# A change to a kernel

A Trainium2 kernel in raw Bass. Each change is traced through the code before it is run; then its result is given, and at the end why.

## The kernel

This version passes the check below. Parts that the changes do not touch are left out, as marked.

~~~python
import itertools
from contextlib import ExitStack
import concourse.bass as bass
from concourse import mybir
F32 = mybir.dt.float32
F32R = mybir.dt.float32r
BF16 = mybir.dt.bfloat16
I32 = mybir.dt.int32
ALU = mybir.AluOpType
ACT = mybir.ActivationFunctionType
AX = mybir.AxisListType
P = 128
# ... lines 13 to 22 left out
class FfnSems:
    def __init__(self, sem, tag):
        self.stat = sem(tag + "stat")
        self.var_done = sem(tag + "var_done")
        self.rstd_done = sem(tag + "rstd_done")
        self.shift_done = sem(tag + "shift_done")
# ... lines 29 to 35 left out
        self.sig_done = sem(tag + "sig_done")
# ... lines 37 to 44 left out
        self.wT_done = sem(tag + "wT_done")
# ... lines 46 to 54 left out
        self.res_done = sem(tag + "res_done")
class AttentionSems:
    def __init__(self, sem):
# ... lines 58 to 63 stand in the diff
        self.zlo_done = sem("a_zlo_done")
        self.q_done = sem("a_q_done")
        self.qhi_done = sem("a_qhi_done")
        self.qlo_done = sem("a_qlo_done")
# ... lines 68 to 79 stand in the diff
    E, I, _ = W1.shape
    NT = B * S // P
    TG = 4
    GT = TG * P
    NG = NT // TG
    F = E * I + Ws1.shape[0]
    NCH = F // P
    NC = E * I // P
    QT = S // P
    EG = E // N_GRP
    UN = 2
    AHEAD = 4
    HB = 3
    RING = 6
# ... lines 94 to 99 stand in the diff
    out_v = out.rearrange("b (t p) d -> p (b t) d", p=P)
    scratch = nc.dram_tensor("scratch", [2, NG, E, GT], F32, kind="Internal").ap()
    with ExitStack() as ctx:
        def sb(name, shape, dt=F32):
            return ctx.enter_context(nc.sbuf_tensor(name, shape, dt))
        def sem(name):
            return ctx.enter_context(nc.semaphore(name))
        x_sb = sb("x_sb", [P, NT + PADT, D])
        w_raw = sb("w_raw", [P, 2 * NCH * P])
# ... lines 109 to 122 left out
        vw = sb("vw", [P, D])
        bias_bc = sb("bias_bc", [P, E])
        ident = sb("ident", [P, P])
# ... lines 126 to 134 left out
        rstd, wroot = roots[:, 0:TG], roots[:, TG:2 * TG]
# ... lines 136 to 141 stand in the diff
        x_hi = sb("x_hi", [P, UN, GT], F32R)
        x_lo = sb("x_lo", [P, UN, GT], F32R)
# ... lines 144 to 159 left out
        wb = sb("wb", [P, UN, NC, GT])
        s_sb = sb("s_sb", [P, RING, GT])
        shared = sb("shared", [P, PR * S])
        shared_r = sb("shared_r", [P, 2 * RING * GT], F32R)
# ... lines 164 to 166 left out
        oT = sb("oT", [P, GT])
        zn = sb("zn", [P, UN, QT, D])
# ... lines 169 to 171 left out
        q_lo = [x_lo[:].rearrange("p u n -> p (u n)"), shared_r[:, S:2 * S]]
        nmax = sb("nmax", [P, UN, QT])
        rsum = sb("rsum", [P, UN, QT])
# ... lines 175 to 183 stand in the diff
        tr_ps = psum[:, 5, :]
        lg_ps = psum[:, 6, 0:P]
# ... lines 186 to 192 stand in the diff
                ends = itertools.accumulate((TG * E,) * 5 + (TG * N_GRP,) * 2 + (E, 2 * TG, TG))
                cut = [home[:, a:b] for a, b in itertools.pairwise((0, *ends))]
# ... lines 195 to 199 left out
                self.bias = cut[7]
# ... lines 201 to 207 stand in the diff
        x_in = [sem(f"x_in{g}") for g in range(4)]
# ... lines 209 to 215 left out
        FF = [FfnSems(sem, "f0_"), FfnSems(sem, "f1_")]
        AT = AttentionSems(sem)
        def wait(eng, s, value):
            if not (isinstance(value, int) and value <= 0):
                eng.wait_ge(s, value)
        def nothing(step):
# ... lines 222 to 224 left out
        def _(sp):
# ... lines 226 to 232 left out
            for g in range(2, 4):
                sp.dma_start(x_sb[:, TG * g:TG * (g + 1), :], x_v[:, TG * g:TG * (g + 1), :]).then_inc(x_in[g], 16)
            sp.dma_start(x_sb[:, 4 * TG:NT, :], x_v[:, 4 * TG:NT, :]).then_inc(x_rest, 16)
            sp.dma_start(qk_raw[:, 0, :], Qw).then_inc(small_in, 16)
            sp.dma_start(qk_raw[:, 1, :], Kw).then_inc(small_in, 16)
# ... lines 238 to 253 stand in the diff
                        cs = slice(half * NC // 2, (half + 1) * NC // 2)
                        for e in range(P // I):
                            src = scratch[phase, bass.ds(n, 1)].rearrange("n (c e) t -> (n e) c t", e=P // I)[e:e + 1, cs, :]
                            sp.dma_start(wb[e * I:(e + 1) * I, u, cs], src.broadcast_to([I, NC // 2, GT])).then_inc(F.w_loaded[u][half], 16)
# ... lines 258 to 276 stand in the diff
        def _(pool):
            nc.gpsimd.memset(ident[:], 0.0).then_inc(self_done, 1)
# ... lines 279 to 285 left out
            nc.gpsimd.memset(x_sb[:, NT:NT + PADT, :], 0.0).then_inc(const_done, 1)
            def inv_std(S_, n, var, out_, readers):
                pool.wait_ge(S_.var_done, n + 1)
                for r, count in readers:
                    wait(pool, r, count)
# ... lines 291 to 296 stand in the diff
                    wait(pool, F.scw_done, g)
                    nc.gpsimd.tensor_tensor(wroot, wsum, neg_half[:, 0:TG], ALU.pow).then_inc(F.norm_done, 1)
# ... lines 299 to 304 left out
                def x_lo_part(g, u):
                    pool.wait_ge(F.xhi_done, g + 1)
                    nc.gpsimd.tensor_tensor(x_lo[:, u, :], x_f[:, u, :], x_hi[:, u, :].bitcast(F32),
                                            ALU.subtract).then_inc(F.xlo_done, 1)
                def inv(n):
                    inv_std(F, n, var, rstd, [(F.xn_done, n), (F.xn2_done, n)])
                def inv_and_norm_root(g):
# ... lines 312 to 316 left out
                    nc.gpsimd.tensor_tensor(roots[:], powers[:], neg_half[:, 0:2 * TG], ALU.pow).then_inc(F.rstd_done, 1)
                def start():
                    inv(0)
                    inv(1)
                    if F is FF[0]:
# ... lines 322 to 338 stand in the diff
                            j = u * NCH + c
                            if c == 1 and not last:
                                inv_and_norm_root(g)
                            if c == 6 and not last:
# ... lines 343 to 358 stand in the diff
            copy = lambda o, i, scale=1.0: nc.scalar.activation(o, i, ACT.Copy, scale=scale)
            sc.dma_start(w2_raw[:, 0:NC, :].rearrange("h c (j i) -> h (c j) i", i=I),
                         W2.rearrange("e h i -> h e i")).then_inc(w2_in, 16)
            sc.dma_start(w2_raw[:, NC, :], Ws2).then_inc(w2_in, 16)
            sc.wait_ge(const_done, 1)
            nc.scalar.activation(warm[:], neg_half[:], ACT.Sigmoid)
            def normalise(F, g, t):
                if t == 0:
                    sc.wait_ge(F.shift_done, g + 1)
                    wait(sc, F.xnT_done, g)
                ins = nc.scalar.activation(xn[:, t, :], x_sb[:, bass.ds(g * TG + t, 1), :].rearrange("p t d -> p (t d)"),
                                           ACT.Identity, bias=shift[:, t:t + 1], scale=rstd[:, t:t + 1])
                if t == TG // 2 - 1:
                    ins.then_inc(F.xn_done, 1)
                if t == TG - 1:
                    ins.then_inc(F.xn2_done, 1)
            def ffn(F, phase):
# ... lines 376 to 391 left out
                def wT_copy(g, src):
                    sc.wait_ge(F.scwT_done, g + 1)
                    wait(sc, F.w_stored, 16 * g)
                    copy(wT[:], src[0:E * TG, 0:P]).then_inc(F.wT_done, 1)
# ... lines 396 to 435 left out
                def start(k):
                    for n in range(PREP):
                        if k == (1, 3, 9, 16)[n]:
                            first_half(n)
                        if k == (2, 4, 10, 17)[n]:
                            x_copy(n, n % UN, tr_ps)
                        if n < 3 and k == (3, 5, 11)[n]:
                            sigmoid(n, n % UN, tr_ps, by_exp=True)
# ... lines 444 to 450 stand in the diff
                    for u in range(UN):
# ... lines 452 to 470 left out
                def run(first_extra, last_extra):
# ... lines 472 to 478 left out
            def attention(close_ffn, start_ffn, lead_ffn):
                A = AT
                def z_hi_copy(b, u, half, src):
                    sc.wait_ge(A.t_done, 2 * b + half + 1)
                    copy(z_hi[:, u, half * 512:half * 512 + 512], src).then_inc(A.zhi_done, 1)
                def q_hi_copy(b, u, half, src):
# ... lines 485 to 557 stand in the diff
                flat = lambda a, k: a[:, 4 * k:4 * k + 4, :].rearrange("p c n -> p (c n)")
                if w < 2:
                    copy(flat(w1_hi, w), src).then_inc(wt_hi, 1)
# ... lines 561 to 569 left out
            def attention_matrix():
                copy(identb[:], ident[:]).then_inc(m_copied, 1)
                sc.wait_ge(m_done, 1)
                copy(m_f[:], o_ps[1][:, 0:P], scale=float(D) ** -0.5).then_inc(m_copied, 1)
                sc.wait_ge(m_copied, 2)
                copy(m_hi[:], m_f[:]).then_inc(m_hi_done, 1)
            sc.wait_ge(const_done, 4)
# ... lines 577 to 586 stand in the diff
            tt = nc.vector.tensor_tensor
            f32 = lambda ap: ap.bitcast(F32)
            v.wait_ge(const_done, 4)
            nc.vector.memset(cand[:, :, E:E + 4], ABSENT).then_inc(FF[0].stat, 1)
            nc.vector.memset(scw[:, E:, :], 0.0).then_inc(FF[0].stat, 1)
            n_const = 2
            v.wait_ge(FF[0].stat, n_const)
            def weights_lo(w):
                v.wait_ge(wt_hi, w + 1)
                src = wt_ps[w]
# ... lines 597 to 609 left out
            def norm_mean(S_, n, bn_, mv_, tiles, base):
                v.wait_ge(S_.stat, base + n * (2 * tiles) + tiles)
                carry(0)
                for t in range(tiles):
                    nc.vector.bn_aggr(mv_[:, t, :], bn_[:, t, :]).then_inc(S_.stat, 1)
            def norm_eps(S_, n, mv_, tiles, base, out_):
                v.wait_ge(S_.stat, base + (n + 1) * (2 * tiles))
                nc.vector.tensor_scalar(out_, mv_[:, 0:tiles, 1], LN_EPS, None, ALU.add).then_inc(S_.var_done, 1)
            def ffn(F, phase):
# ... lines 619 to 621 left out
                def home(g, beyond):
                    return on_sb if phase == 1 and isinstance(g, int) and g <= beyond else on_ps
# ... lines 624 to 631 left out
                def stats(g, tiles):
                    norm_stats(F, bn, g * TG, tiles)
                def mean(g):
                    wait(v, F.shift_done, g)
                    norm_mean(F, g, bn, home(g, PREP).mv, TG, base)
                    norm_eps(F, g, home(g, PREP).mv, TG, base, var)
                def normalise(g, t):
                    v.wait_ge(F.shift_done, g + 1)
                    wait(v, F.xnT_done, g)
                    ins = nc.vector.tensor_scalar(xn[:, t, :], x_sb[:, bass.ds(g * TG + t, 1), :].rearrange("p t d -> p (t d)"),
                                                  rstd[:, t:t + 1], shift[:, t:t + 1], ALU.mult, ALU.add)
                    if t == TG - 1:
                        ins.then_inc(F.xn2_done, 1)
# ... lines 645 to 652 stand in the diff
                    def after(k):
# ... lines 654 to 869 left out
            def attention(close_ffn, start_ffn, lead_ffn):
                A = AT
                def z_lo_part(b, u, half, src):
                    v.wait_ge(A.zhi_done, 2 * b + half + 1)
                    cs = slice(half * 512, half * 512 + 512)
                    tt(z_lo[:, u, cs], src, f32(z_hi[:, u, cs]), ALU.subtract).then_inc(A.zlo_done, 1)
                def q_lo_part(b, u, half, src):
                    v.wait_ge(A.qhi_done, 2 * b + half + 1)
                    cs = slice(half * 512, half * 512 + 512)
                    tt(q_lo[u][:, cs], src, f32(q_hi[u][:, cs]), ALU.subtract).then_inc(A.qlo_done, 1)
                def row_max(b, t, u):
# ... lines 881 to 908 stand in the diff
                        stats(0, 0)
                    if k == 1:
                        stats(0, 1)
# ... lines 912 to 973 stand in the diff
            opening0()
            begin_attention, run_attention, end_attention = attention(close0, start1, lead1)
            run0(nothing, begin_attention)
# ... lines 977 to 980 left out
        def _(pe):
            mm = nc.tensor.matmul
# ... lines 983 to 986 left out
            def weights_transpose(w):
                dst = wt_ps[w]
# ... lines 989 to 1004 left out
            def ffn(F, phase):
# ... lines 1006 to 1018 left out
                def w_transpose(g, dst, sigmoids=0):
                    pe.wait_ge(F.scw_done, g + 1)
                    wait(pe, F.sig_done, sigmoids)
                    wait(pe, F.wT_done, g)
                    nc.tensor.transpose(dst[:, 0:P], scw[:].rearrange("p e t -> p (e t)"), ident[:]).then_inc(F.scwT_done, 1)
# ... lines 1024 to 1046 left out
                def opening():
# ... lines 1048 to 1072 left out
                    w_transpose(1, wT_ps, sigmoids=3)
                    pe.wait_ge(m_copied, 2)
                    lead(AHEAD - 1)
# ... lines 1076 to 1082 stand in the diff
                    if k == 12:
# ... lines 1084 to 1090 stand in the diff
                    for u in range(UN):
                        g = i * UN + u
                        for c in range(NCH):
# ... lines 1094 to 1105 left out
                            if c == 7 and not last:
                                wait(pe, F.xf_done, g + PREP)
                                wait(pe, F.res_done, g)
                                xn_transpose(g + PREP, tr_ps)
# ... lines 1110 to 1117 stand in the diff
                    body(NG // UN - 1, False, True, last_extra)
                def close():
                    o_transpose(NG - 1, NG + 2)
                return opening, start, lead, run, close
# ... lines 1122 to 1131 stand in the diff
                    cs = slice(half * 512, half * 512 + 512)
                    split3(dst, m_hi[:], m_lo[:], z_hi[:, u, cs], z_lo[:, u, cs]).then_inc(A.q_done, 1)
                def score(b, t, u):
                    if t % HQ == 0:
                        pe.wait_ge(A.qlo_done, 2 * b + t // HQ + 1)
                    wait(pe, A.exp_done, QT * b + t - 1)
                    dst = sc_ps[t % 2]
                    w = (t + 1) * P
                    qs = slice(t * P, (t + 1) * P)
                    for c0 in range(0, w, 512):
                        c1 = min(c0 + 512, w)
# ... lines 1143 to 1246 stand in the diff
            opening0()
            begin_attention, run_attention, end_attention = attention(close0, start1, lead1)
            run0(nothing, begin_attention)
# ... lines 1250 to 1270 left out
~~~

## The check

Each version is built for the chip and then run in the instruction-level simulator with its race detector on. The run must end, and the outputs must be finite and agree with the reference within bounds. A version can fail by a data race, a semaphore race, a deadlock, NaN or inf, wrong values, a read of memory that it has not written, or a refusal by the build. The simulator fills memory that was never written with NaN and refuses most reads of bytes that still belong to an earlier tile.

## Change 1, to the kernel above

~~~diff
--- before.py
+++ after.py
@@ -58,6 +58,7 @@
         self.stat = sem("a_stat")
         self.var_done = sem("a_var_done")
         self.rstd_done = sem("a_rstd_done")
+        self.shift_done = sem("a_shift_done")
         self.zn_done = sem("a_zn_done")
         self.t_done = sem("a_t_done")
         self.zhi_done = sem("a_zhi_done")
@@ -68,12 +69,13 @@
         self.sc_done = sem("a_sc_done")
         self.max_done = sem("a_max_done")
         self.exp_done = sem("a_exp_done")
-        self.tp_done = sem("a_tp_done")
-        self.pT_done = sem("a_pT_done")
-        self.u_done = sem("a_u_done")
+        self.blocks_done = sem("a_blocks_done")
+        self.moved = [sem(f"a_moved{r}") for r in range(4)]
+        self.mixed = sem("a_mixed")
         self.uT_done = sem("a_uT_done")
         self.out_done = sem("a_out_done")
         self.rinv_done = sem("a_rinv_done")
+        self.scaled = sem("a_scaled")
         self.fin_done = sem("a_fin_done")
 def macaron_kernel(nc, x, Qw, Kw, Vw, Wg, bias_corr, W1, W2, Ws1, Ws2, out):
     B, S, D = x.shape
@@ -94,6 +96,10 @@
     WHOLE = (5,)
     PREP = 4
     PR = 4
+    ZHOME = (0, 2, 1, 0, 2, 1, 0, 1)
+    Q = 32
+    NQ = P // Q
+    MOVES = NQ * NQ * 16
     PADT = 3 * TG
     assert D == P and Ws1.shape[0] == P and NCH * UN % RING == 0 and NCH * UN % HB == 0 and NG % UN == 0 and PADT >= QT >= 2 * TG
     x_v = x.rearrange("b (t p) d -> p (b t) d", p=P)
@@ -136,6 +142,7 @@
         a_bn = sb("a_bn", [P, QT, 6])
         a_mv = sb("a_mv", [P, QT, 2])
         a_rstd = sb("a_rstd", [P, QT])
+        a_shift = sb("a_shift", [P, QT])
         shift = sb("shift", [P, TG])
         xn = sb("xn", [P, TG, D])
         x_f = sb("x_f", [P, UN, GT])
@@ -175,9 +182,24 @@
         rinv = sb("rinv", [P, 2, QT // 2])
         prob = shared[:].rearrange("p (r n) -> p r n", r=PR)
         HQ = QT // 2
-        pT = [w_raw[:, 0:HQ * HQ * P].rearrange("p (k q) -> p k q", k=HQ),
-              wb[:, 1].rearrange("p c n -> p (c n)")[:, 0:QT * HQ * P].rearrange("p (k q) -> p k q", k=QT)]
-        uT = s_sb[:, AHEAD:AHEAD + 2, :]
+        HP = QT // 2
+        keys = [2 * r + 2 for r in range(HP)]
+        size = [NQ * n * 2 * Q for n in keys]
+        late = sb("late", [P, size[2]])
+        s_flat = s_sb[:].rearrange("p r n -> p (r n)")
+        wb_flat = wb[:, 1].rearrange("p c n -> p (c n)")
+        r_tail = shared_r[:, 2 * S:2 * S + size[0] + size[1]].bitcast(F32)
+        sent = [s_flat[:, 0:size[0]], s_flat[:, size[0]:size[0] + size[1]], late[:], wb_flat[:, 0:size[3]]]
+        got = [r_tail[:, 0:size[0]], r_tail[:, size[0]:], wb_flat[:, size[3]:size[3] + size[2]], w_raw[:, 0:size[3]]]
+        sent = [ap.rearrange("p (j x) -> p j x", j=NQ) for ap in sent]
+        got = [ap.rearrange("p (i x) -> p i x", i=NQ) for ap in got]
+        z_homes = [zn[:, 0], zn[:, 1], x_f[:].rearrange("p u (t d) -> p (u t) d", d=D)]
+        def z_home(b):
+            return z_homes[ZHOME[b]]
+        def uT(b, half):
+            if half == 0:
+                return wb_flat[:, size[3] + size[2]:size[3] + size[2] + GT]
+            return late[:, 0:GT] if b == B - 1 else s_sb[:, RING - 1, :]
         psum = ctx.enter_context(nc.psum_tensor("psum", [P, 8, 512], F32))
         up_ps = [psum[:, b, :] for b in range(HB)]
         o_ps = [psum[:, 3, :], psum[:, 4, :]]
@@ -186,7 +208,6 @@
         wT_ps = psum[:, 6, P:2 * P]
         v_ps = psum[:, 7, :]
         sc_ps = [psum[:, 0:2, :].rearrange("p a n -> p (a n)"), psum[:, 2:4, :].rearrange("p a n -> p (a n)")]
-        tp_ps = psum[:, 4:6, :].rearrange("p a n -> p (a n)")
         misc_ps = psum[:, 6, :]
         class RouteTiles:
             def __init__(self, home):
@@ -201,7 +222,7 @@
                 self.mv = per_tile(cut[8])
                 self.wsum = cut[9]
         on_sb, on_ps = RouteTiles(rt_sb[:]), RouteTiles(v_ps)
-        q_ps, z_ps = psum[:, 1, :], psum[:, 3, :]
+        half_ps = psum[:, 4, :]
         u_ps = psum[:, 7, :]
         wt_ps = [psum[:, b, :] for b in (0, 1, 3, 4, 2)]
         N_SETS = len(wt_ps)
@@ -238,16 +259,19 @@
             sp.dma_start(vw[:], Vw).then_inc(small_in, 16)
             def ffn(phase):
                 F = FF[phase]
-                def spread(n, u):
+                def keep(n):
                     sp.wait_ge(F.wT_done, n + 1)
                     row = scratch[phase, bass.ds(n, 1)].rearrange("n e (t p) -> (n e t) p", p=P)
                     sp.dma_start(row, wT[:]).then_inc(F.w_stored, 16)
+                def spread(n, u):
                     sp.wait_ge(F.w_stored, 16 * (n + 1))
                     if phase == 1 and isinstance(n, int) and n < UN:
                         if n == 0:
                             sp.wait_ge(FF[0].s_done, NG * NCH)
                         else:
-                            sp.wait_ge(AT.u_done, 2 * B)
+                            sp.wait_ge(AT.mixed, HP * B - 1)
+                            sp.wait_ge(AT.moved[HP - 1], MOVES * B)
+                            sp.wait_ge(AT.out_done, 2 * B - 1)
                     if not (isinstance(n, int) and n < 2):
                         sp.wait_ge(F.s_done, NCH * (n - 2) + NC)
                     for half in range(2):
@@ -258,19 +282,40 @@
                 def store(g):
                     sp.wait_ge(F.res_done, g + 1)
                     sp.dma_start(out_v[:, bass.ds(g * TG, TG), :], x_sb[:, bass.ds(g * TG, TG), :]).then_inc(stored, 16)
-                for n in range(2 * UN):
+                if phase == 1:
+                    last = B - 1
+                    move(last, 0)
+                    move(last, 1)
+                    keep(0)
+                    move(last, 2)
+                    spread(0, 0)
+                    move(last, 3)
+                    keep(1)
+                    spread(1, 1)
+                for n in range(0 if phase == 0 else UN, 2 * UN):
+                    keep(n)
                     spread(n, n % UN)
                     if phase == 1 and n == 2 * UN - 1:
                         store(n - 3)
                 with sp.Fori(2, NG // UN) as i:
                     for u in range(UN):
+                        keep(i * UN + u)
                         spread(i * UN + u, u)
                         if phase == 1:
                             store(i * UN + u - 3)
                 if phase == 1:
                     for g in range(NG - 3, NG):
                         store(g)
+            def move(b, r):
+                sp.wait_ge(AT.blocks_done, QT * b + 2 * r + 2)
+                wait(sp, AT.mixed, HP * (b - 1) + r + 1)
+                for i in range(NQ):
+                    for j in range(NQ):
+                        sp.dma_start(got[r][j * Q:(j + 1) * Q, i], sent[r][i * Q:(i + 1) * Q, j]).then_inc(AT.moved[r], 16)
             ffn(0)
+            for b in range(B - 1):
+                for r in range(HP):
+                    move(b, r)
             ffn(1)
             sp.wait_ge(stored, 16 * NG)
         @block.gpsimd
@@ -291,6 +336,10 @@
                 nc.gpsimd.tensor_tensor(out_, var, neg_half[:, 0:out_.shape[1]], ALU.pow).then_inc(S_.rstd_done, 1)
             def attention_inv(b):
                 inv_std(AT, b, a_mv[:, :, 1], a_rstd[:], [(AT.zn_done, 2 * b)])
+            def finish(b, half):
+                pool.wait_ge(AT.scaled, 2 * b + half + 1)
+                xs = x_sb[:, b * QT + half * HQ:b * QT + (half + 1) * HQ, :].rearrange("p t d -> p (t d)")
+                nc.gpsimd.tensor_tensor(xs, oT[:], xs, ALU.add).then_inc(AT.fin_done, 1)
             def ffn(F):
                 def norm_root(g):
                     pool.wait_ge(F.wsum_done, g + 1)
@@ -322,17 +371,25 @@
                         x_lo_part(0, 0)
                         norm_root(0)
                         inv(2)
+                        x_lo_part(1, 1)
+                        inv(3)
+                        norm_root(1)
                     else:
+                        finish(B - 3, 0)
                         attention_inv(B - 1)
+                        finish(B - 3, 1)
                         inv(2)
                         x_lo_part(0, 0)
                         norm_root(0)
-                    x_lo_part(1, 1)
-                    inv(3)
-                    norm_root(1)
+                        x_lo_part(1, 1)
+                        finish(B - 2, 0)
+                        finish(B - 2, 1)
+                        inv(3)
+                        norm_root(1)
+                        finish(B - 1, 0)
                     for m in range(AHEAD):
                         lo_part(m, m)
-                def body(i, last):
+                def body(i, first, last):
                     for u in range(UN):
                         g = i * UN + u
                         for c in range(NCH):
@@ -343,16 +400,21 @@
                                 x_lo_part(g + 2, u)
                             if last and F is FF[0] and j == 4:
                                 attention_inv(0)
+                            if first and F is FF[1] and j == 5:
+                                finish(B - 1, 1)
                             if not (last and j + AHEAD >= UN * NCH):
                                 lo_part(i * (UN * NCH) + j + AHEAD, (j + AHEAD) % (UN * NCH))
                 start()
-                body(0, False)
+                body(0, True, False)
                 with pool.Fori(1, NG // UN - 1) as i:
-                    body(i, False)
-                body(NG // UN - 1, True)
+                    body(i, False, False)
+                body(NG // UN - 1, False, True)
             ffn(FF[0])
-            with pool.Fori(1, B - 1) as b:
-                attention_inv(b)
+            attention_inv(1)
+            for b in range(1, B - 2):
+                finish(b - 1, 0)
+                attention_inv(b + 1)
+                finish(b - 1, 1)
             ffn(FF[1])
         @block.scalar
         def _(sc):
@@ -444,7 +506,7 @@
                         if n < 2 and k == (8, 9)[n]:
                             x_hi_copy(n, n)
                         if n < 2 and k == (12, 16)[n]:
-                            wT_copy(n, (tr_ps, u_ps)[n])
+                            wT_copy(n, tr_ps[:, n * P:(n + 1) * P])
                 def lead(c):
                     square(c, c)
                 def body(i, first, last, extra):
@@ -485,73 +547,91 @@
                     sc.wait_ge(A.q_done, 2 * b + half + 1)
                     copy(q_hi[u][:, half * 512:half * 512 + 512], src).then_inc(A.qhi_done, 1)
                 def uT_copy(b, half):
-                    sc.wait_ge(A.u_done, 2 * b + half + 1)
+                    sc.wait_ge(A.mixed, HP * b + 2 * half + 2)
                     wait(sc, A.out_done, 2 * (b - 1) + half + 1)
-                    copy(uT[:, half, :], u_ps).then_inc(A.uT_done, 1)
+                    copy(uT(b, half), u_ps).then_inc(A.uT_done, 1)
                 def exp(b, t, u):
                     m = QT * b + t
                     sc.wait_ge(A.max_done, m + 1)
-                    wait(sc, A.tp_done, m + 1 - PR)
+                    wait(sc, A.blocks_done, m + 1 - PR)
                     w = (t + 1) * P
                     nc.scalar.activation(prob[:, t % PR, 0:w], sc_ps[t % 2][:, 0:w], ACT.Exp, bias=nmax[:, u, t:t + 1],
                                          accum_out=rsum[:, u, t:t + 1]).then_inc(A.exp_done, 1)
-                def pT_copy(b, t):
-                    m = QT * b + t
-                    half, q0 = t // HQ, (t % HQ) * P
-                    sc.wait_ge(A.tp_done, m + 1)
-                    if t % HQ == 0:
-                        wait(sc, A.u_done, 2 * (b - 1) + half + 1)
-                    copy(pT[half][:, 0:t + 1, q0:q0 + P],
-                         tp_ps[:, 0:(t + 1) * P].rearrange("p (k q) -> p k q", q=P)).then_inc(A.pT_done, 1)
+                def normalise_z(b, half):
+                    sc.wait_ge(A.shift_done, b + 1)
+                    earlier = [o for o in range(b) if ZHOME[o] == ZHOME[b]]
+                    if earlier:
+                        sc.wait_ge(A.mixed, HP * (earlier[-1] + 1))
+                    for t in range(half * HQ, (half + 1) * HQ):
+                        ins = nc.scalar.activation(z_home(b)[:, t, :], x_sb[:, b * QT + t, :], ACT.Identity,
+                                                   bias=a_shift[:, t:t + 1], scale=a_rstd[:, t:t + 1])
+                    ins.then_inc(A.zn_done, 1)
+                def scale_out(b, half):
+                    sc.wait_ge(A.out_done, 2 * b + half + 1)
+                    sc.wait_ge(A.rinv_done, 2 * b + half + 1)
+                    wait(sc, A.fin_done, 2 * b + half)
+                    src = (misc_ps, half_ps)[half]
+                    for t in range(HQ):
+                        ins = copy(oT[:, t * P:(t + 1) * P], src[:, t * P:(t + 1) * P], scale=rinv[:, half, t:t + 1])
+                    ins.then_inc(A.scaled, 1)
                 def begin(k):
+                    if k == 7:
+                        normalise_z(0, 0)
+                    if k == 8:
+                        normalise_z(0, 1)
                     if k == 10:
                         z_hi_copy(0, 0, 0, misc_ps)
                     if k == 13:
                         z_hi_copy(0, 0, 1, u_ps)
                     if k == 16:
                         q_hi_copy(0, 0, 0, misc_ps)
-                def body(i, first, last):
-                    for u in range(UN):
-                        b = i * UN + u
-                        old = not (first and u == 0)
-                        new = not (last and u == UN - 1)
-                        for t in range(QT):
-                            if t == 0 and not old:
-                                close_ffn()
-                            if t >= 2:
-                                pT_copy(b, t - 2)
-                            elif old:
-                                pT_copy(b - 1, QT + t - 2)
-                            if t == 7 and new:
-                                q_hi_copy(b + 1, 1 - u, 0, misc_ps)
-                            exp(b, t, u)
-                            if t == (3 if old else 2):
-                                q_hi_copy(b, u, 1, q_ps)
-                            if t == 3 and old:
-                                uT_copy(b - 1, 1)
-                            if t == 0 and old:
-                                uT_copy(b - 1, 0)
-                            if t == 1 and old:
-                                z_hi_copy(b, u, 1, z_ps)
-                            if t == 5 and new:
-                                z_hi_copy(b + 1, 1 - u, 0, misc_ps)
-                            if last:
-                                start_ffn(u * QT + t)
+                def body(b, u, old, new, last):
+                    for t in range(QT):
+                        if t == 0 and not old:
+                            close_ffn()
+                        if t == 5 and old:
+                            uT_copy(b - 1, 1)
+                        if t == 7 and new:
+                            q_hi_copy(b + 1, 1 - u, 0, misc_ps)
+                        exp(b, t, u)
+                        if t == 0 and old:
+                            uT_copy(b - 1, 0)
+                        if t == 1 and old:
+                            z_hi_copy(b, u, 1, half_ps)
+                        if t == 2 and old:
+                            scale_out(b - 1, 0)
+                        if t == 3:
+                            q_hi_copy(b, u, 1, half_ps)
+                        if t == 4 and new:
+                            normalise_z(b + 1, 0)
+                        if t == 5 and new:
+                            z_hi_copy(b + 1, 1 - u, 0, misc_ps)
+                            normalise_z(b + 1, 1)
+                        if t == 6 and old:
+                            scale_out(b - 1, 1)
+                        if last:
+                            start_ffn(u * QT + t)
                 def run():
-                    body(0, True, False)
-                    with sc.Fori(1, B // UN - 1) as i:
-                        body(i, False, False)
-                    body(B // UN - 1, False, True)
+                    for b in range(B):
+                        body(b, b % UN, b > 0, b < B - 1, b >= B - UN)
                     uT_copy(B - 1, 0)
-                    pT_copy(B - 1, QT - 2)
-                    pT_copy(B - 1, QT - 1)
                     start_ffn(16)
-                    for c in range(AHEAD - 1):
+                    sc.wait_ge(A.blocks_done, QT * B - 2)
+                    lead_ffn(0)
+                    scale_out(B - 1, 0)
+                    for c in range(1, AHEAD - 1):
                         lead_ffn(c)
-                    uT_copy(B - 1, 1)
                     start_ffn(17)
+                    sc.wait_ge(A.blocks_done, QT * B)
                     lead_ffn(AHEAD - 1)
-                return begin, run
+                def end(k):
+                    if k == 3:
+                        uT_copy(B - 1, 1)
+                    if k == 5:
+                        scale_out(B - 1, 1)
+                    if k == 8:
+                        sc.wait_ge(A.fin_done, 2 * B)
+                return begin, run, end
             def weights_hi(w):
                 sc.wait_ge(wt_done, w + 1)
                 src = wt_ps[w]
@@ -577,10 +657,10 @@
             opening0, _, _, run0, close0 = ffn(FF[0], 0)
             _, start1, lead1, run1, close1 = ffn(FF[1], 1)
             opening0()
-            begin_attention, run_attention = attention(close0, start1, lead1)
+            begin_attention, run_attention, end_attention = attention(close0, start1, lead1)
             run0(nothing, begin_attention)
             run_attention()
-            run1(nothing, nothing)
+            run1(end_attention, nothing)
             close1()
         @block.vector
         def _(v):
@@ -645,8 +725,8 @@
                 def route(g, u, part):
                     done = [sum(STEPS[:part])]
                     score = scores[:, u]
-                    T = home(g, PREP - 2)
-                    first_on_ps = PREP - 1 if phase == 1 else 0
+                    T = home(g, PREP - 1)
+                    first_on_ps = PREP if phase == 1 else 0
                     def do(ins):
                         ins.then_inc(F.route, 1)
                         done[0] += 1
@@ -881,28 +961,28 @@
                     v.wait_ge(A.sc_done, QT * b + t + 1)
                     nc.vector.tensor_reduce(nmax[:, u, t:t + 1], sc_ps[t % 2][:, 0:(t + 1) * P], AX.X, ALU.max,
                                             negate=True).then_inc(A.max_done, 1)
+                def transpose_blocks(b, t):
+                    v.wait_ge(A.exp_done, QT * b + t + 1)
+                    r = t // 2
+                    wait(v, A.moved[r], MOVES * b)
+                    to = sent[r].rearrange("p j (k t q) -> p k j t q", t=2, q=Q)[:, 0:t + 1, :, t % 2, :]
+                    nc.vector.transpose(to, prob[:, t % PR, 0:(t + 1) * P].rearrange("p (k j q) -> p k j q", j=NQ, q=Q)
+                                        ).then_inc(A.blocks_done, 1)
                 def stats(b, half):
                     norm_stats(A, a_bn, b * QT, range(half * HQ, (half + 1) * HQ))
                 def mean(b):
+                    wait(v, A.shift_done, b)
+                    norm_mean(A, b, a_bn, a_mv, QT, 0)
+                def eps(b):
+                    norm_eps(A, b, a_mv, QT, 0, a_mv[:, :, 1])
+                def z_shift(b):
+                    v.wait_ge(A.rstd_done, b + 1)
                     wait(v, A.zn_done, 2 * b)
-                    norm_mean(A, b, a_bn, a_mv, QT, 0)
-                def normalise(b, u, half):
-                    v.wait_ge(A.rstd_done, b + 1)
-                    wait(v, A.u_done, 2 * (b - 1))
-                    for t in range(half * HQ, (half + 1) * HQ):
-                        ins = nc.vector.tensor_scalar(zn[:, u, t, :], x_sb[:, bass.ds(b * QT + t, 1), :].rearrange("p t d -> p (t d)"),
-                                                      a_mv[:, t, 0:1], a_rstd[:, t:t + 1], ALU.subtract, ALU.mult)
-                    ins.then_inc(A.zn_done, 1)
-                def finish(b, u, half):
+                    nc.vector.scalar_tensor_tensor(a_shift[:], a_mv[:, :, 0], -1.0, a_rstd[:], ALU.mult, ALU.mult).then_inc(A.shift_done, 1)
+                def sum_inverse(b, u, half):
                     v.wait_ge(A.exp_done, QT * b + (half + 1) * HQ)
+                    wait(v, A.scaled, 2 * (b - 1) + half + 1)
                     nc.vector.reciprocal(rinv[:, half, :], rsum[:, u, half * HQ:(half + 1) * HQ]).then_inc(A.rinv_done, 1)
-                    v.wait_ge(A.out_done, 2 * b + half + 1)
-                    v.wait_ge(A.rinv_done, 2 * b + half + 1)
-                    for t in range(HQ):
-                        xs = x_sb[:, bass.ds(b * QT + half * HQ + t, 1), :].rearrange("p t d -> p (t d)")
-                        ins = nc.vector.scalar_tensor_tensor(xs, misc_ps[:, t * P:(t + 1) * P], rinv[:, half, t:t + 1], xs,
-                                                             ALU.mult, ALU.add)
-                    ins.then_inc(A.fin_done, 1)
                 def begin(k):
                     if k == 0:
                         v.wait_ge(FF[0].res_done, S // GT)
@@ -912,62 +992,60 @@
                     if k == 2:
                         mean(0)
                     if k == 3:
-                        norm_eps(A, 0, a_mv, QT, 0, a_mv[:, :, 1])
-                    if k == 7:
-                        normalise(0, 0, 0)
-                    if k == 9:
-                        normalise(0, 0, 1)
+                        eps(0)
+                    if k == 6:
+                        z_shift(0)
                     if k == 11:
                         z_lo_part(0, 0, 0, misc_ps)
                     if k == 14:
                         z_lo_part(0, 0, 1, u_ps)
                     if k == 17:
                         q_lo_part(0, 0, 0, misc_ps)
-                def body(i, first, last):
-                    for u in range(UN):
-                        b = i * UN + u
-                        old = not (first and u == 0)
-                        new = not (last and u == UN - 1)
-                        for t in range(QT):
-                            if t == 5 and old:
-                                finish(b - 1, 1 - u, 1)
-                            row_max(b, t, u)
-                            if t == 0 and not old:
-                                close_ffn()
-                                v.wait_ge(FF[0].res_done, NG)
-                            if t < 2 and new:
-                                stats(b + 1, t)
-                            if t == 2 and old:
-                                z_lo_part(b, u, 1, z_ps)
-                                finish(b - 1, 1 - u, 0)
-                            if t == 2 and new:
-                                mean(b + 1)
-                            if t == 3 and new:
-                                norm_eps(A, b + 1, a_mv, QT, 0, a_mv[:, :, 1])
-                            if t == (3 if old else 2):
-                                q_lo_part(b, u, 1, q_ps)
-                            if t == 3 and new:
-                                normalise(b + 1, 1 - u, 0)
-                            if t == 5 and new:
-                                z_lo_part(b + 1, 1 - u, 0, misc_ps)
-                                normalise(b + 1, 1 - u, 1)
-                            if t == 7 and new:
-                                q_lo_part(b + 1, 1 - u, 0, misc_ps)
-                            if last:
-                                start_ffn(u * QT + t)
+                def body(b, u, old, new, last):
+                    for t in range(QT):
+                        row_max(b, t, u)
+                        if t == 0 and not old:
+                            close_ffn()
+                            v.wait_ge(FF[0].res_done, NG)
+                        if t == 7 and new:
+                            q_lo_part(b + 1, 1 - u, 0, misc_ps)
+                        if t == 2 and old:
+                            z_lo_part(b, u, 1, half_ps)
+                        if t == 3:
+                            q_lo_part(b, u, 1, half_ps)
+                        if t > 0:
+                            transpose_blocks(b, t - 1)
+                        elif old:
+                            transpose_blocks(b - 1, QT - 1)
+                        if t == 1 and old:
+                            sum_inverse(b - 1, 1 - u, 1)
+                        if t < 2 and new:
+                            stats(b + 1, t)
+                        if t == 1 and new:
+                            mean(b + 1)
+                        if t == 2 and new:
+                            eps(b + 1)
+                        if t == 4 and new:
+                            z_shift(b + 1)
+                        if t == 5:
+                            sum_inverse(b, u, 0)
+                        if t == 5 and new:
+                            z_lo_part(b + 1, 1 - u, 0, misc_ps)
+                        if last:
+                            start_ffn(u * QT + t)
                 def run():
-                    body(0, True, False)
-                    with v.Fori(1, B // UN - 1) as i:
-                        body(i, False, False)
-                    body(B // UN - 1, False, True)
-                    b, u = B - 1, (B - 1) % UN
+                    for b in range(B):
+                        body(b, b % UN, b > 0, b < B - 1, b >= B - UN)
+                    transpose_blocks(B - 1, QT - 1)
+                    sum_inverse(B - 1, (B - 1) % UN, 1)
                     start_ffn(16)
-                    finish(b, u, 0)
+                    v.wait_ge(A.moved[0], MOVES * B)
+                    v.wait_ge(A.moved[1], MOVES * B)
                     for c in range(AHEAD):
                         lead_ffn(c)
                 def end(k):
-                    if k == 0:
-                        finish(B - 1, (B - 1) % UN, 1)
+                    if k == 8:
+                        v.wait_ge(A.uT_done, 2 * B)
                 return begin, run, end
             opening0, _, _, run0, close0 = ffn(FF[0], 0)
             _, start1, lead1, run1, close1 = ffn(FF[1], 1)
@@ -1076,7 +1154,8 @@
                 def start(k):
                     for n in range(PREP):
                         if k == (2, 4, 10, 17)[n]:
-                            pe.wait_ge(*((AT.pT_done, QT * (B - 2)), (F.sig_done, 1), (AT.pT_done, QT * (B - 1)), (AT.pT_done, QT * B))[n])
+                            if n > 0:
+                                pe.wait_ge(*((F.sig_done, 1), (F.sig_done, 2), (F.wT_done, 2))[n - 1])
                             xn_transpose(n, tr_ps)
                         if n < 3 and k == (3, 5, 11)[n]:
                             logits(n, n % UN, tr_ps)
@@ -1084,7 +1163,7 @@
                         pe.wait_ge(F.sig_done, 3)
                         w_transpose(0, tr_ps)
                     if k == 16:
-                        w_transpose(1, u_ps)
+                        w_transpose(1, tr_ps[:, P:2 * P])
                 def lead(c):
                     up(0, c, c, c, 0)
                 def body(i, first, last, extra):
@@ -1110,8 +1189,6 @@
                             down(g, c, m, j, u)
                             extra(j)
                 def run(first_extra, last_extra):
-                    if phase == 1:
-                        pe.wait_ge(AT.pT_done, QT * B)
                     body(0, True, False, first_extra)
                     with pe.Fori(1, NG // UN - 1) as i:
                         body(i, False, False, nothing)
@@ -1122,10 +1199,11 @@
             def attention(close_ffn, start_ffn, lead_ffn):
                 A = AT
                 N1 = FF[1]
-                def z_transpose(b, u, half, dst):
+                def z_transpose(b, half, dst):
                     pe.wait_ge(A.zn_done, 2 * b + half + 1)
+                    wait(pe, A.scaled, 2 * (b - 2) + half + 1)
                     for t in range(HQ):
-                        ins = nc.tensor.transpose(dst[:, t * P:(t + 1) * P], zn[:, u, half * HQ + t, :], ident[:])
+                        ins = nc.tensor.transpose(dst[:, t * P:(t + 1) * P], z_home(b)[:, half * HQ + t, :], ident[:])
                     ins.then_inc(A.t_done, 1)
                 def q_product(b, u, half, dst):
                     pe.wait_ge(A.zlo_done, 2 * b + half + 1)
@@ -1143,104 +1221,76 @@
                         ins = split3(dst[:, c0:c1], q_hi[u][:, qs], q_lo[u][:, qs], z_hi[:, u, c0:c1], z_lo[:, u, c0:c1],
                                      stop=(c1 < w))
                     mm(dst[:, t * P:w], identb[:], maskb[:], start=False, stop=True).then_inc(A.sc_done, 1)
-                def prob_transpose(b, t):
-                    m = QT * b + t
-                    pe.wait_ge(A.exp_done, m + 1)
-                    wait(pe, A.pT_done, m)
-                    if t == HQ and isinstance(b, int) and b >= B - 2:
-                        pe.wait_ge(*((N1.sig_done, 2), (N1.wT_done, 1))[b - (B - 2)])
-                    for k in range(t + 1):
-                        ins = nc.tensor.transpose(tp_ps[:, k * P:(k + 1) * P], prob[:, t % PR, k * P:(k + 1) * P], ident[:])
-                    ins.then_inc(A.tp_done, 1)
-                def mix(b, u, half, k0, k1):
-                    last = (half + 1) * HQ
-                    if k0 == 0:
-                        pe.wait_ge(A.pT_done, QT * b + last)
-                        wait(pe, A.uT_done, 2 * b + half)
-                    for k in range(k0, k1):
-                        q0 = max(0, k - half * HQ) * P
-                        ins = mm(u_ps[:, q0:], zn[:, u, k, :], pT[half][:, k, q0:], start=(k == 0), stop=(k == last - 1))
-                    if k1 == last:
-                        ins.then_inc(A.u_done, 1)
+                def mix(b, r):
+                    pe.wait_ge(A.moved[r], MOVES * (b + 1))
+                    if r % 2 == 0:
+                        wait(pe, A.uT_done, 2 * b + r // 2)
+                    to = u_ps[:, r % 2 * 2 * P:(r % 2 + 1) * 2 * P].rearrange("p (t i q) -> p i t q", i=NQ, t=2)
+                    p_ = got[r].rearrange("p i (k t q) -> p k i t q", t=2, q=Q)
+                    for key in range(keys[r]):
+                        t0 = 1 if key == keys[r] - 1 else 0
+                        ins = mm(to[:, :, t0:, :], z_home(b)[:, key, :], p_[:, key, :, t0:, :], start=(key == 0),
+                                 stop=(key == keys[r] - 1))
+                    ins.then_inc(A.mixed, 1)
                 def values(b, half):
                     pe.wait_ge(A.uT_done, 2 * b + half + 1)
-                    if half == 0 and not (isinstance(b, int) and b == B - 1):
-                        pe.wait_ge(A.qlo_done, 2 * b + 3)
-                    else:
-                        pe.wait_ge(A.fin_done, 2 * b + half)
+                    dst = (misc_ps, half_ps)[half]
                     for t in range(HQ):
-                        ins = mm(misc_ps[:, t * P:(t + 1) * P], uT[:, half, t * P:(t + 1) * P], vw[:], start=True, stop=True)
+                        ins = mm(dst[:, t * P:(t + 1) * P], uT(b, half)[:, t * P:(t + 1) * P], vw[:], start=True, stop=True)
                     ins.then_inc(A.out_done, 1)
                 def begin(k):
                     if k == 10:
-                        z_transpose(0, 0, 0, misc_ps)
+                        z_transpose(0, 0, misc_ps)
                     if k == 12:
-                        z_transpose(0, 0, 1, u_ps)
+                        z_transpose(0, 1, u_ps)
                     if k == 15:
                         q_product(0, 0, 0, misc_ps)
-                def body(i, first, last):
-                    for u in range(UN):
-                        b = i * UN + u
-                        old = not (first and u == 0)
-                        new = not (last and u == UN - 1)
-                        for t in range(QT):
-                            if t == 0 and old:
-                                prob_transpose(b - 1, QT - 2)
-                            score(b, t, u)
-                            if t == 7 and new:
-                                q_product(b + 1, 1 - u, 0, misc_ps)
-                            if t == 0 and not old:
-                                close_ffn()
-                            if t == 2 and not old:
-                                pe.wait_ge(FF[0].res_done, NG)
-                            if t >= 2:
-                                prob_transpose(b, t - 2)
-                            elif t == 1 and old:
-                                prob_transpose(b - 1, QT - 1)
-                            if t == 1 and old:
-                                values(b - 1, 0)
-                                pe.wait_ge(A.exp_done, QT * b)
-                                z_transpose(b, u, 1, z_ps)
-                            if t == (3 if old else 2):
-                                pe.wait_ge(A.exp_done, QT * b + 1)
-                                q_product(b, u, 1, q_ps)
-                            if t == 2 and old:
-                                mix(b - 1, 1 - u, 1, 0, HQ)
-                            if t == 3 and old:
-                                mix(b - 1, 1 - u, 1, HQ, QT)
-                            if t == 4 and old:
-                                values(b - 1, 1)
-                            if t == 5 and new:
-                                wait(pe, A.fin_done, 2 * b)
-                                z_transpose(b + 1, 1 - u, 0, misc_ps)
-                            if t == 7:
-                                mix(b, u, 0, 0, HQ)
-                            if last:
-                                start_ffn(u * QT + t)
+                def body(b, u, old, new, last):
+                    for t in range(QT):
+                        score(b, t, u)
+                        if t == 0 and not old:
+                            close_ffn()
+                        if t == 1 and old:
+                            z_transpose(b, 1, half_ps)
+                            values(b - 1, 0)
+                        if t == 3:
+                            q_product(b, u, 1, half_ps)
+                        if t == 3 and old:
+                            mix(b - 1, 2)
+                        if t == 4 and old:
+                            mix(b - 1, 3)
+                        if t == 5 and new:
+                            z_transpose(b + 1, 0, misc_ps)
+                        if t == 5 and old:
+                            values(b - 1, 1)
+                        if t == 7 and new:
+                            q_product(b + 1, 1 - u, 0, misc_ps)
+                        if t == 7:
+                            mix(b, 0)
+                            mix(b, 1)
+                        if last:
+                            start_ffn(u * QT + t)
                 def run():
                     pe.wait_ge(m_ready, 1)
-                    body(0, True, False)
-                    with pe.Fori(1, B // UN - 1) as i:
-                        body(i, False, False)
-                    body(B // UN - 1, False, True)
-                    b, u = B - 1, (B - 1) % UN
-                    prob_transpose(b, QT - 2)
-                    values(b, 0)
+                    for b in range(B):
+                        body(b, b % UN, b > 0, b < B - 1, b >= B - UN)
+                    pe.wait_ge(A.exp_done, QT * B - 1)
+                    lead_ffn(0)
+                    lead_ffn(1)
+                    values(B - 1, 0)
+                    start_ffn(16)
                     pe.wait_ge(A.exp_done, QT * B)
-                    lead_ffn(0)
-                    prob_transpose(b, QT - 1)
-                    start_ffn(16)
-                    for c in range(1, AHEAD - 1):
-                        lead_ffn(c)
-                    pe.wait_ge(N1.wT_done, UN)
-                    mix(b, u, 1, 0, QT)
+                    lead_ffn(2)
+                    mix(B - 1, 2)
                     start_ffn(17)
                     lead_ffn(AHEAD - 1)
                 def end(k):
-                    if k == 0:
+                    if k == 1:
+                        mix(B - 1, 3)
+                    if k == 4:
                         values(B - 1, 1)
-                    if k == 1:
-                        pe.wait_ge(A.fin_done, 2 * B)
+                    if k == 8:
+                        pe.wait_ge(A.scaled, 2 * B)
                 return begin, run, end
             opening0, _, _, run0, close0 = ffn(FF[0], 0)
             _, start1, lead1, run1, close1 = ffn(FF[1], 1)
~~~

### Trace

**Step 1, the hunks.**
- Semaphores: adds `shift_done`, `blocks_done`, `moved[0..3]`, `mixed`, `scaled`; drops `tp_done`, `pT_done`, `u_done`.
- Constants: `ZHOME`, `Q=32`, `NQ=4`, `MOVES=256`.
- New SBUF: `a_shift`, `late`. New views `sent`, `got`, `z_homes`, `uT` over `s_sb`, `wb[:,1]`, `shared_r`, `w_raw`, `x_f`.
- PSUM: `tp_ps`, `q_ps`, `z_ps` go; `half_ps` is bank 4.
- SP: `keep` split from `spread`; `move(b,r)` issues 16 SBUF-to-SBUF DMAs.
- Pool: `finish` adds `oT` into `x_sb`.
- ScalarE: `normalise_z`, `scale_out`; loop unrolled; `wT_copy` reads `tr_ps`.
- VectorE: `transpose_blocks`, `z_shift`, `sum_inverse`; route homes shift by one.
- PE: `prob_transpose` goes; new `mix`, `values`, waits.

**Step 2, sizes.** `ZHOME` has 8 entries, so B=8. `sc_ps` is 1024 wide, so QT=8, HQ=HP=4, NG=16. `c == 7` and `NCH*UN % 6 == 0` fit NCH=9, NC=8. `keys` = 2,4,6,8 and `size` = 512, 1024, 1536, 2048.
- `wb_flat` has 4096 columns: `sent[3]` 0:2048, `got[2]` 2048:3584, `uT(.,0)` 3584:4096, an exact fit.
- `s_flat` 0:1536 is slots 0 to 2; `uT(.,1)` is slot 5, but `late[:, 0:GT]` for b = B-1.
- `r_tail` is 2048:3584 of 6144, above `q_lo[1]` at 1024:2048.
- `got[3]` takes 2048 of the 2304 columns of `w_raw`.

All views are in bounds. SBUF grows by about 6 KiB per partition; the total cannot be formed, since allocations are left out.

**Step 3, operand legality.** The Trainium skill, "VectorE: DVE Perf Modes", states that this engine transposes 32×32 blocks SBUF to SBUF, which matches `prob` to `sent`. Pool `finish` touches only `oT` and `x_sb`, both SBUF. Each DMA slices partitions on dim 0 only. `got[0]` and `got[1]` are F32 views of the F32R tensor `shared_r`, so source and destination dtypes match and the SP DMA does not cast. On whether the build objects to an F32 write into that tensor, or to three free dims on the transpose, the Trainium skill does not say. This stays open and carries no verdict.

**Step 4, data layout.** `prob[(i,b), (k,j,a)]` becomes `sent[(i,a), j,k,t,b]`. `move` copies `sent[r][i*Q:.., j]` to `got[r][j*Q:.., i]`, giving `got[(j,a), i,k,t,b]`: key on partitions, query on columns. `to` is rearranged `p (t i q) -> p i t q`, the same order as `p_`. The arithmetic is right.

**Step 5, who writes `sent[r]` before `move` reads it?** The writer is `to = sent[r]...[:, 0:t + 1, :, t % 2, :]`. For r=2, `keys[2]=6`:
- t=4 writes k=0..4 in the half t%2=0.
- t=5 writes k=0..5 in the half t%2=1.

The block k=5, half 0 has no writer. Each j slice has 384 columns laid out (k t q), so this block is columns 320:352 of every slice: 320:352, 704:736, 1088:1120 and 1472:1504 of `late`, on all 128 partitions.

The reader is `sp.dma_start(got[r][...], sent[r][i * Q:(i + 1) * Q, j])`, which takes the whole 384-column slice. Does anything fill the gap first? For r=0, 1 and 3 the same gap lies in `s_sb` and `wb`, which the first FFN phase uses (the `wb` load is printed, the `s_sb` writer is left out). `sent[2]` is `late[:]`, a new tensor, so every use of it stands in the diff. Its only other writer is `uT_copy(B-1, 1)` into `late[:, 0:GT]`, at the very end. There is no memset. `mix` skips the block with `t0 = 1 if key == keys[r] - 1`, so it never reaches PSUM, but the DMA itself reads it. `move(0,2)` therefore reads never-written bytes of `late` on every schedule it is reached.

**Step 6, is `move(0,2)` reached?** It waits `blocks_done >= 6`; its `mixed` wait is −4+3 and is skipped. `transpose_blocks(0,5)` runs at VectorE t=6.
- PE t=3 `q_product` needs `zlo_done 2`, given in `begin` at k=14.
- VectorE t=4 `z_shift(1)` needs `rstd_done 2`; Pool's `attention_inv(1)` needs `eps(1)` at t=2 and `zn_done 2` from `begin`.
- ScalarE t=4 `normalise_z(1,0)` has `earlier` empty.
- `exp(0,4)` waits `blocks_done 1`, given at VectorE t=1.

No wait points forward, so the DMA issues within batch 0.

**Step 7, removed waits in batch 0.** `pe.wait_ge(FF[0].res_done, NG)` is gone, and `q_product(0,0,1)` now writes bank 4, which is `o_ps[1]`. VectorE waits `res_done >= NG` at t=0, then runs `row_max(0,1)`. `exp(0,1)` follows it, and `score(0,3)` waits `exp_done 2`. That chain precedes `q_product`. The first writes to `s_sb`, `x_f` and `r_tail` follow `sc_done` of batch 0; "PSUM — Partial Sum Buffer" states that matmuls complete in program order, so the FFN matmul reads are finished by then.

**Step 8, banks 4, 6, 7 in a middle batch, b=3.**
- Bank 4: `z_transpose(3,1)` waits `scaled 4`, which is `scale_out(1,1)`. `q_product` waits `zlo_done 8`. `values(2,1)` follows `score(3,4)`, which waits `qlo_done 8`.
- Bank 6: `values(2,0)` follows `score(3,0)` with `qlo_done 7`. `z_transpose(4,0)` waits `scaled 5`, which is `scale_out(2,0)`.
- Bank 7: `mix(2,2)` waits `uT_done 5`, `mix(3,0)` waits `uT_done 6`. The `start=True` of an odd r comes after the even group has ended, so clearing the bank's bits loses no partial sum.

**Step 9, the shared `moved[r]` counter.** "DMA: Bandwidth & Descriptors" warns that a later DMA's increments can fill a count. `move(b+1,r)` waits `mixed >= 4b+r+1`, which follows PE's wait for `256*(b+1)`. VectorE's wait for `256*b` in tile 2r precedes the `blocks_done` that releases `move(b,r)`; the repeat in tile 2r+1 does too. Every wait meets a full total.

**Step 10, z homes and `oT`.** `normalise_z(7,0)` reuses `zn[:,1]` from batch 5 and waits `mixed 24`, which is `mix(5,3)` at PE body 6, t=4. That needs only `transpose_blocks(5,7)` from t=0, so no cycle forms. `scale_out(b,h)` waits `fin_done 2b+h`, one behind itself, and Pool's `finish` order matches: (0,0), (0,1) up to (7,1). `sum_inverse` waits `scaled` before rewriting `rinv`.

**Step 11, the tail.** `spread(1,1)` waits `mixed 31`, `moved[3] 2048` and `out_done 15`, covering `got[2]`, `sent[3]` and `uT(.,0)`. `uT_copy(7,1)` writes `late` after `mixed 32`, later than `move(7,2)`. The bodies of `start_ffn`, `lead_ffn` and the route are left out, and all of this lies after batch 0.

**Step 12, forecast.** The one fault that follows from the printed lines is step 5: the 16 DMAs of `move(0,2)` read four 32-column blocks of `late` that nothing has written. It is certain on every schedule and is met in batch 0, ahead of anything in the tail. The F32 view of `shared_r`, the transpose operand shape and the SBUF total could stop the build earlier, but none is shown to. If the simulator let the copy through, the NaN would land in a block that `mix` skips. The expected failure is a read of unwritten memory.

Verdict before the run: it reads memory that it has not written, or goes out of bounds (chance of passing: 14 in 100).

### Result

The version read memory that it had not written, or went out of bounds.

~~~text
RuntimeError: Attempt to read data for sbuf tensor late (id: 66) accessed memory that's partially uninitialized
~~~

## Trying a fix

Step 5 found this fault. The tensor `late` in the message is `sent[2]`, and its "partially uninitialized" part is key block 5, half 0, of each 384-column slice that `move(0, 2)` copies. A repair must give those bytes a value before the first copy; one ordered fill of `late` does so.

~~~diff
--- before.py
+++ after.py
@@ -237,4 +237,5 @@
         FF = [FfnSems(sem, "f0_"), FfnSems(sem, "f1_")]
         AT = AttentionSems(sem)
+        late_done = sem("late_done")
         def wait(eng, s, value):
             if not (isinstance(value, int) and value <= 0):
@@ -330,4 +331,5 @@
                                     pattern=[[-1, P]], channel_multiplier=1).then_inc(const_done, 1)
             nc.gpsimd.memset(x_sb[:, NT:NT + PADT, :], 0.0).then_inc(const_done, 1)
+            nc.gpsimd.memset(late[:], 0.0).then_inc(late_done, 1)
             def inv_std(S_, n, var, out_, readers):
                 pool.wait_ge(S_.var_done, n + 1)
@@ -986,4 +988,5 @@
                 def begin(k):
                     if k == 0:
+                        v.wait_ge(late_done, 1)
                         v.wait_ge(FF[0].res_done, S // GT)
                         stats(0, 0)
~~~

VectorE waits for Pool's fill before any `transpose_blocks`, and `blocks_done` carries that order to SP, so every byte of `late` is written before `move(0, 2)`. No existing count shifts. The cost is one more semaphore, whose total rests on left-out lines but is likely small enough. The simulator stopped in batch 0, so a race or wait fault in later batches or in the FFN tail may still be hidden; that is the main risk. Chance of passing: 72 in 100.

The patched version passed the check.

The run confirms that the fill and its `late_done` wait let the check pass; the patched version was not run on a chip. The patch only quiets the check, since `mix` computes what it did before. It gives up one semaphore, a Pool fill and a wait of VectorE on Pool in `begin`. The gaps for r=0, 1 and 3 still hold leftover values and need no mend. The semaphore total was a guess at left-out lines. The sentence that a repair must give those bytes a value is too strict: copies that leave out the unwritten block would also keep to the rule.

## Why change 1 failed

The deciding rule comes from the check and the message: a plain DMA copy whose SBUF source covers unwritten bytes is refused, whether or not the values are used. Before the change no such copy stood here: `pT_copy` wrote keys `0:t + 1` of each query tile, and the old `mix` read `pT[half][:, k, q0:]`, which starts at the first query tile that has key k.

By the code, only the checker objects: `mix` sets `t0 = 1` for the last key and never reads the copied gap.

The trace in hindsight. Step 5 decided it, with the real cause and correct columns; step 6 showed the DMA is reached.

Step 10 is false at "needs only `transpose_blocks(5,7)`". `mix(5,3)` also stands behind `score(6,4)`, which waits `qlo_done` 14 and `exp_done` 51, and behind `mix(5,2)`, which waits `uT_done` 11. ScalarE's part of these precedes `normalise_z(7,0)`, so no cycle forms there.

The first run shows that the build accepted the F32 view of `shared_r`, the transpose shape and the SBUF total. Step 11 is false in part at "The bodies of `start_ffn`, `lead_ffn` and the route are left out": ScalarE's and PE's `start` and `lead` stand in the listing and the diff, at least in part. Step 2 inferred NCH=9 and NC=8, since the input shapes are not printed. Step 5's `s_sb` writer and the tail in step 11 rested on left-out lines; the patched version clears them for the simulator.

To carry over. When a change adds a new staging tensor that is filled in a triangular pattern and then copied by whole slices, compare the written index set with the DMA's source range. Blocks that the final consumer skips are still read by the copy, so they need a writer first or must be left out of the copy.
